# A change to a kernel

A Trainium2 kernel in raw Bass. Each change is traced through the code before it is run; then its result is given, and at the end why.

## The inputs

The reference program's inputs, by name, type and shape:

~~~text
r_dense: float32 [2048, 13]
r_sparse_idx: int32 [2048, 26]
L0_rec_emb_tables: float32 [26, 12500, 64]
L0_rec_dw1: float32 [13, 64]
L0_rec_db1: float32 [64]
L0_rec_dw2: float32 [64, 64]
L0_rec_db2: float32 [64]
L0_rec_ow1: float32 [2079, 512]
L0_rec_ob1: float32 [512]
L0_rec_ow2: float32 [512, 256]
L0_rec_ob2: float32 [256]
L0_rec_ow3: float32 [256, 128]
L0_rec_ob3: float32 [128]
L0_rec_ow4: float32 [128, 1]
L0_rec_ob4: float32 [1]
~~~

## The kernel

This version passes the check below.

~~~python
from contextlib import ExitStack
import numpy as np
import concourse.bass as bass
from concourse import mybir
F32 = mybir.dt.float32
I32 = mybir.dt.int32
U32 = mybir.dt.uint32
ALU = mybir.AluOpType
ACT = mybir.ActivationFunctionType
P = 128
TILES = 2
GROUPS = [(0, 4), (4, 8), (8, 12), (12, 13)]
def kernel_body(
    nc: bass.Bass,
    dense_t: bass.AP,
    idx: bass.AP,
    row_base: bass.AP,
    table: bass.AP,
    dw1: bass.AP,
    dw2: bass.AP,
    ow1: bass.AP,
    ow1_pairs: bass.AP,
    ow2: bass.AP,
    ow3: bass.AP,
    ow4: bass.AP,
    biases: bass.AP,
    ident: bass.AP,
    out: bass.AP,
    V: int,
):
    ND, B = dense_t.shape
    D = dw1.shape[1]
    H1, H2, H3 = ow1.shape[1], ow2.shape[1], ow3.shape[1]
    N = TILES * P
    MACROS = B // N
    NF = idx.shape[2] // TILES
    NP = NF // 2
    SLOTS = NF + 1
    NDELTA = (SLOTS - 1) // 2
    QUAD = 32
    PC = 3
    PR = SLOTS // PC * NDELTA
    M1, M2 = H1 // P, H2 // P
    CHUNK = 512
    COLS = TILES * NF
    assert SLOTS % PC == 0 and PR <= P and 2 * D == P and H3 == P and GROUPS[-1][1] == NP
    with ExitStack() as ctx:
        def sb(name, shape, dt=F32):
            return ctx.enter_context(nc.sbuf_tensor(name, shape, dt))
        def psum(name, shape):
            return ctx.enter_context(nc.psum_tensor(name, shape, F32))
        def sem(name):
            return ctx.enter_context(nc.semaphore(name))
        tr_ps = psum("tr_ps", [P, 2, CHUNK])
        l1_ps = psum("l1_ps", [P, 2, CHUNK])
        gram_ps = psum("gram_ps", [P, 2 * TILES, CHUNK])
        idx_raw = sb("idx_raw", [P, MACROS, COLS], I32)
        base_sb = sb("base_sb", [P, COLS], I32)
        wrap = sb("wrap", [P, MACROS, COLS])
        idx_f = sb("idx_f", [P, MACROS, COLS])
        all_rows = sb("all_rows", [P, (MACROS + 1) * COLS], U32)
        rows = sb("rows", [P, TILES, NF], U32)
        emb = sb("emb", [P, TILES, NP, 2 * D])
        feat = sb("feat", [P, QUAD, N])
        gram_b = sb("gram_b", [P, TILES, SLOTS + NDELTA, QUAD])
        pairs_b = sb("pairs_b", [P, TILES, SLOTS, NDELTA])
        pairs = sb("pairs", [PR, PC, N])
        dense_sb = sb("dense_sb", [ND, B])
        dense_h = sb("dense_h", [D, B])
        dense_e = sb("dense_e", [D, B])
        dw1_sb = sb("dw1_sb", [ND, D])
        dw2_sb = sb("dw2_sb", [D, D])
        w1_sb = sb("w1_sb", [P, NP, H1])
        w1d_sb = sb("w1d_sb", [D, H1])
        w1p_sb = sb("w1p_sb", [PR, PC, H1])
        w2_sb = sb("w2_sb", [P, M1, H2])
        w3_sb = sb("w3_sb", [P, M2, H3])
        w4_sb = sb("w4_sb", [P, 1])
        bias_sb = sb("bias_sb", [P, 10])
        ident_sb = sb("ident_sb", [P, P])
        h1 = sb("h1", [P, M1, N])
        h2 = sb("h2", [P, M2, N])
        h3 = sb("h3", [P, N])
        y = sb("y", [1, B])
        OB1, OB2, OB3 = 0, M1, M1 + M2
        DB1, DB2, OB4 = OB3 + 1, OB3 + 2, OB3 + 3
        idx_in = sem("idx_in")
        gather_turn = sem("gather_turn")
        gram_turn = sem("gram_turn")
        dense_w_in = sem("dense_w_in")
        ident_in = sem("ident_in")
        w1_in = [sem(f"w1_in{n}") for n in range(len(GROUPS))]
        w1x_in = sem("w1x_in")
        w234_in = sem("w234_in")
        gathered = [[sem(f"gathered{t}_{n}") for n in range(NP)] for t in range(TILES)]
        out_stored = sem("out_stored")
        idx_step = sem("idx_step")
        rows_done = sem("rows_done")
        rows_in = sem("rows_in")
        zeros_in = sem("zeros_in")
        gram_turned = sem("gram_turned")
        dve_evac = sem("dve_evac")
        h1_dve = sem("h1_dve")
        h2_dve = sem("h2_dve")
        h3_ready = sem("h3_ready")
        dense_h_ready = sem("dense_h_ready")
        dense_e_ready = sem("dense_e_ready")
        dense_in = sem("dense_in")
        act_evac = sem("act_evac")
        gram_ext = sem("gram_ext")
        pairs_picked = sem("pairs_picked")
        h1_act = sem("h1_act")
        h2_act = sem("h2_act")
        y_ready = sem("y_ready")
        dense1_done = sem("dense1_done")
        dense2_done = sem("dense2_done")
        transposed = sem("transposed")
        gram_done = sem("gram_done")
        pairs_done = sem("pairs_done")
        l1_done = sem("l1_done")
        l2_done = sem("l2_done")
        l3_done = sem("l3_done")
        l4_done = sem("l4_done")
        TR_A, TR_B = [1, 2, 3, 4], [5, 6, 7, 8]
        EV_A, EV_B = [1, 1, 2, 2], [3, 3, 5, 4]
        EV_PAIRS = [4, 5]
        TR_N, EV_N = 8, 5
        w1_dram = ow1[D:D + NP * P, :].rearrange("(k p) n -> p k n", p=P)
        block = ctx.enter_context(nc.Block())
        @block.sync
        def _(sp):
            sp.dma_start(idx_raw[:], idx).then_inc(idx_in, 16)
            sp.dma_start(base_sb[:], row_base).then_inc(idx_in, 16)
            sp.dma_start(ident_sb[:], ident).then_inc(ident_in, 16)
            for n, (a, b) in enumerate(GROUPS):
                sp.dma_start(w1_sb[:, a:b, :], w1_dram[:, a:b, :]).then_inc(w1_in[n], 16)
            sp.dma_start(w1d_sb[:], ow1[0:D, :]).then_inc(w1x_in, 16)
            sp.dma_start(w1p_sb[:], ow1_pairs.rearrange("(c r) n -> r c n", r=PR)).then_inc(w1x_in, 16)
            sp.dma_start(w2_sb[:], ow2.rearrange("(k p) n -> p k n", p=P)).then_inc(w234_in, 16)
            sp.dma_start(w3_sb[:], ow3.rearrange("(k p) n -> p k n", p=P)).then_inc(w234_in, 16)
            sp.dma_start(w4_sb[:], ow4).then_inc(w234_in, 16)
            sp.wait_ge(y_ready, MACROS)
            sp.dma_start(out.rearrange("b o -> o b"), y[:]).then_inc(out_stored, 16)
            sp.wait_ge(out_stored, 16)
        @block.gpsimd
        def _(pool):
            def gather(t):
                for k in range(NP):
                    for e in range(2):
                        c = 2 * k + e
                        pool.indirect_dma_start(
                            out=emb[:, t, k, e * D:(e + 1) * D], out_offset=None, in_=table,
                            in_offset=bass.IndirectOffsetOnAxis(ap=rows[:, t, c:c + 1], axis=0),
                        ).then_inc(gathered[t][k], 16)
            with pool.Fori(0, MACROS) as m:
                for t in range(TILES):
                    pool.wait_ge(rows_in, m * TILES + t + 1)
                    pool.sem_inc(gather_turn, 1)
                    gather(t)
        @block.vector
        def _(dve):
            def next_rows(m, t):
                nc.vector.tensor_copy(rows[:, t, :], all_rows[:, bass.ds(m * COLS + t * NF, NF)]).then_inc(rows_in, 1)
            dve.wait_ge(idx_in, 32)
            step = 0
            for a, b in ((0, 1), (1, MACROS)):
                r, w, f = idx_raw[:, a:b, :], wrap[:, a:b, :], idx_f[:, a:b, :]
                base = base_sb[:].rearrange("p (o c) -> p o c", o=1).to_broadcast([P, b - a, COLS])
                nc.vector.tensor_scalar(w, r, 0.0, float(V), ALU.is_lt, ALU.mult).then_inc(idx_step, 1)
                dve.wait_ge(idx_step, step + 1)
                nc.vector.tensor_tensor(f, r, w, ALU.add).then_inc(idx_step, 1)
                dve.wait_ge(idx_step, step + 2)
                nc.vector.tensor_scalar(w, f, 0.0, float(V - 1), ALU.max, ALU.min).then_inc(idx_step, 1)
                dve.wait_ge(idx_step, step + 3)
                nc.vector.tensor_tensor(all_rows[:, a * COLS:b * COLS].rearrange("p (m c) -> p m c", c=COLS),
                                        w, base, ALU.add).then_inc(rows_done, 1)
                step += 3
                if a == 0:
                    dve.wait_ge(rows_done, 1)
                    for t in range(TILES):
                        next_rows(0, t)
            nc.vector.memset(all_rows[:, MACROS * COLS:], 0).then_inc(rows_done, 1)
            nc.vector.memset(feat[0:D, SLOTS:QUAD, :], 0.0).then_inc(zeros_in, 1)
            def evac_features(m, t, n):
                a, b = GROUPS[n]
                cols = slice(t * P, (t + 1) * P)
                src = tr_ps[:, n % 2, 0:(b - a) * P].rearrange("p (k c) -> p k c", c=P)
                dve.wait_ge(transposed, m * TR_N + (TR_A, TR_B)[t][n])
                nc.vector.tensor_copy(feat[:, a:b, cols], src)
                nc.vector.tensor_copy(feat[0:D, NP + a:NP + b, cols], src[D:P]).then_inc(dve_evac, 1)
            def turn_gram(m, t):
                dve.wait_ge(gram_done, m * TILES + t + 1)
                src = gram_ps[:, 2 * t:2 * t + 2, :].rearrange("p k (j g) -> p g (k j)", g=QUAD)[:, 0:SLOTS, :]
                nc.vector.transpose(gram_b[:, t, 0:SLOTS, :], src).then_inc(gram_turned, 1)
            def small_layers(m):
                dve.wait_ge(l2_done, (m + 1) * M2)
                nc.vector.tensor_scalar(h2[:, 1, :], gram_ps[:, 1, 0:N], bias_sb[:, OB2 + 1:OB2 + 2], 0.0,
                                        ALU.add, ALU.max).then_inc(h2_dve, 1)
                dve.wait_ge(l3_done, m + 1)
                nc.vector.tensor_scalar(h3[:], gram_ps[:, 2, 0:N], bias_sb[:, OB3:OB3 + 1], 0.0,
                                        ALU.add, ALU.max).then_inc(h3_ready, 1)
            def body(m, before):
                evac_features(m, 0, 1)
                if before is not None:
                    small_layers(before)
                evac_features(m, 0, 3)
                next_rows(m + 1, 0)
                turn_gram(m, 0)
                evac_features(m, 1, 1)
                evac_features(m, 1, 3)
                next_rows(m + 1, 1)
                turn_gram(m, 1)
                dve.wait_ge(pairs_done, m * TILES + 2)
                nc.vector.tensor_copy(pairs[:, :, P:2 * P],
                                      tr_ps[0:PR, 1, 0:PC * P].rearrange("p (c b) -> p c b", b=P)).then_inc(dve_evac, 1)
                dve.wait_ge(l1_done, m * 2 + 2)
                for j in (2, 3):
                    last = nc.vector.tensor_scalar(h1[:, j, :], l1_ps[:, 1, (j - 2) * N:(j - 1) * N],
                                                   bias_sb[:, OB1 + j:OB1 + j + 1], 0.0, ALU.add, ALU.max)
                last.then_inc(h1_dve, 1)
            dve.wait_ge(dense_w_in, 4 * 16)
            dve.wait_ge(rows_done, 3)
            body(0, None)
            with dve.Fori(1, MACROS) as m:
                body(m, m - 1)
            small_layers(MACROS - 1)
        @block.scalar
        def _(act):
            act.dma_start(bias_sb[:], biases).then_inc(dense_w_in, 16)
            act.dma_start(dense_sb[:], dense_t).then_inc(dense_w_in, 16)
            act.dma_start(dw1_sb[:], dw1).then_inc(dense_w_in, 16)
            act.dma_start(dw2_sb[:], dw2).then_inc(dense_w_in, 16)
            act.wait_ge(dense_w_in, 4 * 16)
            for c in range(B // CHUNK):
                cols = slice(c * CHUNK, (c + 1) * CHUNK)
                act.wait_ge(dense1_done, c + 1)
                nc.scalar.activation(dense_h[:, cols], gram_ps[0:D, c, :], ACT.Relu,
                                     bias=bias_sb[0:D, DB1:DB1 + 1]).then_inc(dense_h_ready, 1)
            for c in range(B // CHUNK):
                cols = slice(c * CHUNK, (c + 1) * CHUNK)
                act.wait_ge(dense2_done, c + 1)
                nc.scalar.activation(dense_e[:, cols], gram_ps[0:D, c, :], ACT.Relu,
                                     bias=bias_sb[0:D, DB2:DB2 + 1]).then_inc(dense_e_ready, 1)
            act.wait_ge(dense_e_ready, B // CHUNK)
            def evac_features(m, t, n):
                a, b = GROUPS[n]
                cols = slice(t * P, (t + 1) * P)
                src = tr_ps[:, n % 2, 0:(b - a) * P].rearrange("p (k c) -> p k c", c=P)
                act.wait_ge(transposed, m * TR_N + (TR_A, TR_B)[t][n])
                nc.scalar.copy(feat[:, a:b, cols], src)
                nc.scalar.copy(feat[0:D, NP + a:NP + b, cols], src[D:P]).then_inc(act_evac, 1)
            def pick_pairs(m, t):
                act.wait_ge(gram_turned, m * TILES + t + 1)
                nc.scalar.copy(gram_b[:, t, SLOTS:SLOTS + NDELTA, SLOTS - NDELTA:SLOTS],
                               gram_b[:, t, 0:NDELTA, SLOTS - NDELTA:SLOTS]).then_inc(gram_ext, 1)
                act.wait_ge(gram_ext, m * TILES + t + 1)
                flat = gram_b[:, t, :, :].rearrange("p g f -> p (g f)")
                src = bass.AP(tensor=flat.tensor, offset=flat.offset + QUAD,
                              ap=[flat.ap[0], [QUAD + 1, SLOTS], [QUAD, NDELTA]])
                nc.scalar.copy(pairs_b[:, t, :, :], src).then_inc(pairs_picked, 1)
            def hidden2(m):
                act.wait_ge(l2_done, m * M2 + 1)
                nc.scalar.activation(h2[:, 0, :], gram_ps[:, 0, 0:N], ACT.Relu,
                                     bias=bias_sb[:, OB2:OB2 + 1]).then_inc(h2_act, 1)
            def result(m):
                act.wait_ge(l4_done, m + 1)
                nc.scalar.activation(y[0:1, bass.ds(m * N, N)], gram_ps[0:1, 3, 0:N], ACT.Identity,
                                     bias=bias_sb[0:1, OB4:OB4 + 1]).then_inc(y_ready, 1)
            def body(m, before):
                evac_features(m, 0, 0)
                nc.scalar.copy(feat[0:D, NF, :], dense_e[:, bass.ds(m * N, N)]).then_inc(dense_in, 1)
                if before is not None:
                    hidden2(before)
                evac_features(m, 0, 2)
                if before is not None:
                    result(before)
                pick_pairs(m, 0)
                evac_features(m, 1, 0)
                act.wait_ge(pairs_done, m * TILES + 1)
                nc.scalar.copy(pairs[:, :, 0:P],
                               tr_ps[0:PR, 0, 0:PC * P].rearrange("p (c b) -> p c b", b=P)).then_inc(act_evac, 1)
                evac_features(m, 1, 2)
                pick_pairs(m, 1)
                act.wait_ge(l1_done, m * 2 + 1)
                for j in (0, 1):
                    last = nc.scalar.activation(h1[:, j, :], l1_ps[:, 0, j * N:(j + 1) * N], ACT.Relu,
                                                bias=bias_sb[:, OB1 + j:OB1 + j + 1])
                last.then_inc(h1_act, 1)
            body(0, None)
            with act.Fori(1, MACROS) as m:
                body(m, m - 1)
            hidden2(MACROS - 1)
            result(MACROS - 1)
        @block.tensor
        def _(pe):
            pe.wait_ge(dense_w_in, 4 * 16)
            for c in range(B // CHUNK):
                nc.tensor.matmul(gram_ps[0:D, c, :], dw1_sb[:], dense_sb[:, c * CHUNK:(c + 1) * CHUNK],
                                 start=True, stop=True).then_inc(dense1_done, 1)
            for c in range(B // CHUNK):
                pe.wait_ge(dense_h_ready, c + 1)
                nc.tensor.matmul(gram_ps[0:D, c, :], dw2_sb[:], dense_h[:, c * CHUNK:(c + 1) * CHUNK],
                                 start=True, stop=True).then_inc(dense2_done, 1)
            pe.wait_ge(ident_in, 16)
            def transposes(m, t, n):
                evac = (act_evac, dve_evac)[n % 2]
                before = {(0, 0): 0, (0, 1): 0, (0, 2): EV_A[0], (0, 3): EV_A[1],
                          (1, 0): EV_A[2], (1, 1): EV_A[3], (1, 2): EV_PAIRS[0], (1, 3): EV_B[1]}[t, n]
                pe.wait_ge(evac, m * EV_N + before)
                a, b = GROUPS[n]
                for k in range(a, b):
                    pe.wait_ge(gathered[t][k], m * 32 + 32)
                    last = nc.tensor.transpose(tr_ps[:, n % 2, (k - a) * P:(k - a + 1) * P], emb[:, t, k, :],
                                               ident_sb[:])
                last.then_inc(transposed, 1)
            def layer1(w, x, first=False, last=False):
                for j in range(M1):
                    mm = nc.tensor.matmul(l1_ps[:, j // 2, (j % 2) * N:(j % 2 + 1) * N], w[:, j * P:(j + 1) * P], x,
                                          start=first and j % 2 == 0, stop=last, skip_group_check=True)
                    if last and j % 2 == 1:
                        mm.then_inc(l1_done, 1)
            def features1(m, a, b):
                for n, (ga, gb) in enumerate(GROUPS):
                    if max(a, ga) < min(b, gb):
                        pe.wait_ge((act_evac, dve_evac)[n % 2], m * EV_N + EV_B[n])
                    for k in range(max(a, ga), min(b, gb)):
                        layer1(w1_sb[:, k, :], feat[:, k, :])
            def gram(m, t):
                pe.sem_inc(gram_turn, 1)
                for j in range(QUAD):
                    for q in range(P // QUAD):
                        s = t * P + q * QUAD + j
                        c = j % 16 * QUAD
                        mm = nc.tensor.matmul(gram_ps[q * QUAD:(q + 1) * QUAD, 2 * t + j // 16, c:c + SLOTS],
                                              feat[0:D, :, s], feat[0:D, 0:SLOTS, s], start=True, stop=True)
                mm.then_inc(gram_done, 1)
            def turn_pairs(m, t):
                pe.wait_ge(pairs_picked, m * TILES + t + 1)
                pe.wait_ge((act_evac, dve_evac)[t], m * EV_N + EV_PAIRS[t] - 1)
                flat = pairs_b[:, t, :, :].rearrange("p f d -> p (f d)")
                for c in range(PC):
                    mm = nc.tensor.transpose(tr_ps[0:PR, t, c * P:(c + 1) * P], flat[:, c * PR:(c + 1) * PR],
                                             ident_sb[:])
                mm.then_inc(pairs_done, 1)
            def layer2(m):
                pe.wait_ge(h1_act, m + 1)
                pe.wait_ge(h1_dve, m + 1)
                for j in range(M2):
                    for k in range(M1):
                        mm = nc.tensor.matmul(gram_ps[:, j, 0:N], w2_sb[:, k, j * P:(j + 1) * P], h1[:, k, :],
                                              start=(k == 0), stop=(k == M1 - 1))
                    mm.then_inc(l2_done, 1)
            def layer3(m):
                pe.wait_ge(h2_act, m + 1)
                pe.wait_ge(h2_dve, m + 1)
                for k in range(M2):
                    mm = nc.tensor.matmul(gram_ps[:, 2, 0:N], w3_sb[:, k, :], h2[:, k, :],
                                          start=(k == 0), stop=(k == M2 - 1))
                mm.then_inc(l3_done, 1)
            def layer4(m):
                pe.wait_ge(h3_ready, m + 1)
                nc.tensor.matmul(gram_ps[0:1, 3, 0:N], w4_sb[:], h3[:], start=True, stop=True).then_inc(l4_done, 1)
            def body(m, before):
                transposes(m, 0, 0)
                transposes(m, 0, 1)
                if before is not None:
                    layer2(before)
                transposes(m, 0, 2)
                transposes(m, 0, 3)
                if before is not None:
                    layer3(before)
                pe.wait_ge(dense_in, m + 1)
                pe.wait_ge(act_evac, m * EV_N + EV_A[2])
                pe.wait_ge(dve_evac, m * EV_N + EV_A[3])
                gram(m, 0)
                if before is not None:
                    layer4(before)
                transposes(m, 1, 0)
                transposes(m, 1, 1)
                pe.wait_ge(h1_act, m)
                pe.wait_ge(h1_dve, m)
                layer1(w1d_sb[:], feat[0:D, NF, :], first=True)
                features1(m, 0, 4)
                turn_pairs(m, 0)
                features1(m, 4, 7)
                transposes(m, 1, 2)
                features1(m, 7, 10)
                transposes(m, 1, 3)
                features1(m, 10, 11)
                if before is not None:
                    pe.wait_ge(y_ready, m)
                pe.wait_ge(dve_evac, m * EV_N + EV_B[3])
                gram(m, 1)
                features1(m, 11, 12)
                turn_pairs(m, 1)
                features1(m, 12, 13)
                pe.wait_ge(dve_evac, m * EV_N + EV_PAIRS[1])
                for c in range(PC):
                    layer1(w1p_sb[:, c, :], pairs[:, c, :], last=(c == PC - 1))
            pe.wait_ge(zeros_in, 1)
            for s in w1_in:
                pe.wait_ge(s, 16)
            pe.wait_ge(w1x_in, 32)
            pe.wait_ge(w234_in, 48)
            body(0, None)
            with pe.Fori(1, MACROS) as m:
                body(m, m - 1)
            layer2(MACROS - 1)
            layer3(MACROS - 1)
            layer4(MACROS - 1)
def pair_rows(slots, deltas, emb_of_slot):
    n = len(emb_of_slot)
    number = {}
    for f in range(n):
        for g in range(f + 1, n):
            number[f, g] = len(number)
    order = []
    for s in range(slots):
        for d in range(1, deltas + 1):
            f, g = emb_of_slot[s], emb_of_slot[(s + d) % slots]
            order.append(number[min(f, g), max(f, g)])
    return order
def kernel(**inputs):
    import numpy as _np
    import concourse.bacc as _bacc
    from concourse import mybir as _mybir
    from concourse.bass_utils import run_bass_kernel_spmd as _run
    x = {k.removeprefix("L0_rec_"): _np.asarray(v) for k, v in inputs.items()}
    NF, V, D = x["emb_tables"].shape
    B = x["r_dense"].shape[0]
    NP, SLOTS = NF // 2, NF + 1
    macros = B // (TILES * P)
    idx = x["r_sparse_idx"].reshape(macros, TILES, P, NF).transpose(2, 0, 1, 3).reshape(P, macros, TILES * NF)
    emb_of_slot = [2 * k + 1 for k in range(NP)] + [2 * k + 2 for k in range(NP)] + [0]
    ow1_pairs = x["ow1"][SLOTS * D:][_np.array(pair_rows(SLOTS, NF // 2, emb_of_slot))]
    biases = _np.zeros((P, 10), _np.float32)
    biases[:, 0:4] = x["ob1"].reshape(4, P).T
    biases[:, 4:6] = x["ob2"].reshape(2, P).T
    biases[:, 6] = x["ob3"]
    biases[0:D, 7] = x["db1"]
    biases[0:D, 8] = x["db2"]
    biases[0, 9] = x["ob4"][0]
    row_base = _np.tile(_np.arange(NF, dtype=_np.int32) * V, (P, TILES))
    arrays = {
        "dense_t_dram": x["r_dense"].T,
        "idx_dram": idx,
        "row_base_dram": row_base,
        "table_dram": x["emb_tables"].reshape(NF * V, D),
        "dw1_dram": x["dw1"],
        "dw2_dram": x["dw2"],
        "ow1_dram": x["ow1"],
        "ow1_pairs_dram": ow1_pairs,
        "ow2_dram": x["ow2"],
        "ow3_dram": x["ow3"],
        "ow4_dram": x["ow4"],
        "biases_dram": biases,
        "ident_dram": _np.eye(P, dtype=_np.float32),
    }
    arrays = {k: _np.ascontiguousarray(v) for k, v in arrays.items()}
    nc = _bacc.Bacc("TRN2", target_bir_lowering=False, num_devices=1)
    args = [nc.dram_tensor(k, a.shape, _mybir.dt.from_np(a.dtype), kind="ExternalInput").ap()
            for k, a in arrays.items()]
    args.append(nc.dram_tensor("out_dram", (B, 1), F32, kind="ExternalOutput").ap())
    kernel_body(nc, *args, V)
    r = _run(nc, [arrays], core_ids=[0])
    return r.results[0]["out_dram"]
~~~

## The check

Each version is built for the chip and then run in the instruction-level simulator with its race detector on. The run must end, and the outputs must be finite and agree with the reference within bounds. A version can fail by a data race, a semaphore race, a deadlock, NaN or inf, wrong values, a read of memory that it has not written, or a refusal by the build. The simulator fills memory that was never written with NaN and refuses most reads of bytes that still belong to an earlier tile. The race detector takes semaphore waits and drains, with what follows from them, as order. Queue order serves between TensorE's matmuls and transposes, except in the row-tile case below; on another engine it does not order a compute instruction's write after an earlier compute instruction's read, whatever the distance. It also counts as data races, when nothing orders them, two engines on one PSUM bank and 32-partition quadrant, reads included; two matmuls from different row tiles of one tiling mode into one bank and quadrant; and two Pool instructions in which different Q7 cores both read or both write the same 16 partitions, the cores being counted from each operand's start partition. A wait on an engine's compute instruction covers its earlier compute instructions. Most reads of SBUF or PSUM bytes last written under another tensor's name are refused, padding included.

## Change 1, to the kernel above

~~~diff
--- before.py
+++ after.py
@@ -9,6 +9,7 @@
 ACT = mybir.ActivationFunctionType
 P = 128
 TILES = 2
+GRAM_PARTS = 8
 GROUPS = [(0, 4), (4, 8), (8, 12), (12, 13)]
 def kernel_body(
     nc: bass.Bass,
@@ -54,6 +55,7 @@
         tr_ps = psum("tr_ps", [P, 2, CHUNK])
         l1_ps = psum("l1_ps", [P, 2, CHUNK])
         gram_ps = psum("gram_ps", [P, 2 * TILES, CHUNK])
+        SMALL = 2
         idx_raw = sb("idx_raw", [P, MACROS, COLS], I32)
         base_sb = sb("base_sb", [P, COLS], I32)
         wrap = sb("wrap", [P, MACROS, COLS])
@@ -194,10 +196,10 @@
                 nc.vector.transpose(gram_b[:, t, 0:SLOTS, :], src).then_inc(gram_turned, 1)
             def small_layers(m):
                 dve.wait_ge(l2_done, (m + 1) * M2)
-                nc.vector.tensor_scalar(h2[:, 1, :], gram_ps[:, 1, 0:N], bias_sb[:, OB2 + 1:OB2 + 2], 0.0,
+                nc.vector.tensor_scalar(h2[:, 1, :], gram_ps[:, SMALL + 1, 0:N], bias_sb[:, OB2 + 1:OB2 + 2], 0.0,
                                         ALU.add, ALU.max).then_inc(h2_dve, 1)
                 dve.wait_ge(l3_done, m + 1)
-                nc.vector.tensor_scalar(h3[:], gram_ps[:, 2, 0:N], bias_sb[:, OB3:OB3 + 1], 0.0,
+                nc.vector.tensor_scalar(h3[:], gram_ps[:, SMALL, 0:N], bias_sb[:, OB3:OB3 + 1], 0.0,
                                         ALU.add, ALU.max).then_inc(h3_ready, 1)
             def body(m, before):
                 evac_features(m, 0, 1)
@@ -260,11 +262,11 @@
                 nc.scalar.copy(pairs_b[:, t, :, :], src).then_inc(pairs_picked, 1)
             def hidden2(m):
                 act.wait_ge(l2_done, m * M2 + 1)
-                nc.scalar.activation(h2[:, 0, :], gram_ps[:, 0, 0:N], ACT.Relu,
+                nc.scalar.activation(h2[:, 0, :], gram_ps[:, SMALL, 0:N], ACT.Relu,
                                      bias=bias_sb[:, OB2:OB2 + 1]).then_inc(h2_act, 1)
             def result(m):
                 act.wait_ge(l4_done, m + 1)
-                nc.scalar.activation(y[0:1, bass.ds(m * N, N)], gram_ps[0:1, 3, 0:N], ACT.Identity,
+                nc.scalar.activation(y[0:1, bass.ds(m * N, N)], gram_ps[0:1, SMALL + 1, 0:N], ACT.Identity,
                                      bias=bias_sb[0:1, OB4:OB4 + 1]).then_inc(y_ready, 1)
             def body(m, before):
                 evac_features(m, 0, 0)
@@ -313,8 +315,8 @@
                     last = nc.tensor.transpose(tr_ps[:, n % 2, (k - a) * P:(k - a + 1) * P], emb[:, t, k, :],
                                                ident_sb[:])
                 last.then_inc(transposed, 1)
-            def layer1(w, x, first=False, last=False):
-                for j in range(M1):
+            def layer1(w, x, first=False, last=False, outs=range(M1)):
+                for j in outs:
                     mm = nc.tensor.matmul(l1_ps[:, j // 2, (j % 2) * N:(j % 2 + 1) * N], w[:, j * P:(j + 1) * P], x,
                                           start=first and j % 2 == 0, stop=last, skip_group_check=True)
                     if last and j % 2 == 1:
@@ -325,15 +327,18 @@
                         pe.wait_ge((act_evac, dve_evac)[n % 2], m * EV_N + EV_B[n])
                     for k in range(max(a, ga), min(b, gb)):
                         layer1(w1_sb[:, k, :], feat[:, k, :])
-            def gram(m, t):
+            def gram_begins():
                 pe.sem_inc(gram_turn, 1)
-                for j in range(QUAD):
+            def gram(t, part):
+                n = QUAD // GRAM_PARTS
+                for j in range(part * n, (part + 1) * n):
                     for q in range(P // QUAD):
                         s = t * P + q * QUAD + j
                         c = j % 16 * QUAD
                         mm = nc.tensor.matmul(gram_ps[q * QUAD:(q + 1) * QUAD, 2 * t + j // 16, c:c + SLOTS],
                                               feat[0:D, :, s], feat[0:D, 0:SLOTS, s], start=True, stop=True)
-                mm.then_inc(gram_done, 1)
+                if part == GRAM_PARTS - 1:
+                    mm.then_inc(gram_done, 1)
             def turn_pairs(m, t):
                 pe.wait_ge(pairs_picked, m * TILES + t + 1)
                 pe.wait_ge((act_evac, dve_evac)[t], m * EV_N + EV_PAIRS[t] - 1)
@@ -342,55 +347,69 @@
                     mm = nc.tensor.transpose(tr_ps[0:PR, t, c * P:(c + 1) * P], flat[:, c * PR:(c + 1) * PR],
                                              ident_sb[:])
                 mm.then_inc(pairs_done, 1)
-            def layer2(m):
-                pe.wait_ge(h1_act, m + 1)
-                pe.wait_ge(h1_dve, m + 1)
-                for j in range(M2):
-                    for k in range(M1):
-                        mm = nc.tensor.matmul(gram_ps[:, j, 0:N], w2_sb[:, k, j * P:(j + 1) * P], h1[:, k, :],
-                                              start=(k == 0), stop=(k == M1 - 1))
-                    mm.then_inc(l2_done, 1)
+            def layer2(m, j):
+                if j == 0:
+                    pe.wait_ge(h1_act, m + 1)
+                    pe.wait_ge(h1_dve, m + 1)
+                for k in range(M1):
+                    mm = nc.tensor.matmul(gram_ps[:, SMALL + j, 0:N], w2_sb[:, k, j * P:(j + 1) * P], h1[:, k, :],
+                                          start=(k == 0), stop=(k == M1 - 1))
+                mm.then_inc(l2_done, 1)
             def layer3(m):
                 pe.wait_ge(h2_act, m + 1)
                 pe.wait_ge(h2_dve, m + 1)
                 for k in range(M2):
-                    mm = nc.tensor.matmul(gram_ps[:, 2, 0:N], w3_sb[:, k, :], h2[:, k, :],
+                    mm = nc.tensor.matmul(gram_ps[:, SMALL, 0:N], w3_sb[:, k, :], h2[:, k, :],
                                           start=(k == 0), stop=(k == M2 - 1))
                 mm.then_inc(l3_done, 1)
             def layer4(m):
                 pe.wait_ge(h3_ready, m + 1)
-                nc.tensor.matmul(gram_ps[0:1, 3, 0:N], w4_sb[:], h3[:], start=True, stop=True).then_inc(l4_done, 1)
+                nc.tensor.matmul(gram_ps[0:1, SMALL + 1, 0:N], w4_sb[:], h3[:], start=True, stop=True).then_inc(l4_done, 1)
             def body(m, before):
                 transposes(m, 0, 0)
                 transposes(m, 0, 1)
                 if before is not None:
-                    layer2(before)
+                    layer2(before, 0)
                 transposes(m, 0, 2)
                 transposes(m, 0, 3)
                 if before is not None:
-                    layer3(before)
+                    layer2(before, 1)
                 pe.wait_ge(dense_in, m + 1)
                 pe.wait_ge(act_evac, m * EV_N + EV_A[2])
                 pe.wait_ge(dve_evac, m * EV_N + EV_A[3])
-                gram(m, 0)
+                gram_begins()
+                gram(0, 0)
+                gram(0, 1)
+                if before is not None:
+                    layer3(before)
+                gram(0, 2)
+                gram(0, 3)
                 if before is not None:
                     layer4(before)
-                transposes(m, 1, 0)
-                transposes(m, 1, 1)
+                gram(0, 4)
+                gram(0, 5)
                 pe.wait_ge(h1_act, m)
                 pe.wait_ge(h1_dve, m)
                 layer1(w1d_sb[:], feat[0:D, NF, :], first=True)
+                gram(0, 6)
+                gram(0, 7)
+                transposes(m, 1, 0)
+                transposes(m, 1, 1)
                 features1(m, 0, 4)
                 turn_pairs(m, 0)
                 features1(m, 4, 7)
                 transposes(m, 1, 2)
-                features1(m, 7, 10)
+                features1(m, 7, 9)
                 transposes(m, 1, 3)
-                features1(m, 10, 11)
+                features1(m, 9, 10)
                 if before is not None:
                     pe.wait_ge(y_ready, m)
                 pe.wait_ge(dve_evac, m * EV_N + EV_B[3])
-                gram(m, 1)
+                gram_begins()
+                for n in range(GRAM_PARTS):
+                    gram(1, n)
+                    if n < M1:
+                        layer1(w1_sb[:, 10, :], feat[:, 10, :], outs=[n])
                 features1(m, 11, 12)
                 turn_pairs(m, 1)
                 features1(m, 12, 13)
@@ -405,7 +424,8 @@
             body(0, None)
             with pe.Fori(1, MACROS) as m:
                 body(m, m - 1)
-            layer2(MACROS - 1)
+            layer2(MACROS - 1, 0)
+            layer2(MACROS - 1, 1)
             layer3(MACROS - 1)
             layer4(MACROS - 1)
 def pair_rows(slots, deltas, emb_of_slot):
~~~

### Trace

1. Hunks in order.
- `GRAM_PARTS = 8` is a new constant.
- `SMALL = 2` is a bank index into `gram_ps`.
- DVE `small_layers`: the h2 read moves from bank index 1 to 3; the h3 read stays at 2.
- ACT `hidden2`: bank 0 becomes 2; `result` stays at 3.
- PE `layer1` gains `outs`, with default `range(M1)`.
- `gram(m, t)` splits into `gram_begins()` (`gram_turn`) and `gram(t, part)`, four j values each; `gram_done` comes on part 7.
- `layer2(m, j)` covers one output half, in bank 2 + j; layer3 is in bank 2 and layer4 in bank 3.
- PE `body` is reordered: the second half of layer2 takes layer3's old place; layer3 and layer4 go between gram parts; the dense layer1 goes inside gram 0; feature 10 is spread over gram 1.
- The tail calls layer2 twice.

2. Do the gram parts cover the same matmuls? `n = QUAD // GRAM_PARTS` is 4, so part 0 takes j 0..3 and part 7 takes j 28..31. Over eight parts j runs 0..31 once. Banks are `2 * t + j // 16`, so tile 0 uses 0 and 1, and tile 1 uses 2 and 3. `if part == GRAM_PARTS - 1` gives one `gram_done` per tile, and `gram_begins()` is called twice per body, as the old two calls did. Coverage is unchanged.

3. Does layer2 in banks 2 and 3 overwrite the previous tile 1 gram before DVE has read it? The reader is `turn_gram(m, 1)`, which increments `gram_turned`. ACT's `pick_pairs(m, 1)` waits for `gram_turned` and later increments `pairs_picked`. PE's `turn_pairs(m, 1)` has `pe.wait_ge(pairs_picked, m * TILES + t + 1)`, which precedes the next body's layer2 on PE. Ordered.

4. Do small-layer accesses meet in one bank? ACT `hidden2` reads bank 2 after `l2_done` reaches m*2+1, which is the j = 0 half, while PE writes j = 1 into bank 3. DVE reads bank 3 after (m+1)*2. Layer3 rewrites bank 2 after `h2_act` and `h2_dve`, so both reads are over. Layer4 writes bank 3 after `h3_ready`, which follows DVE's bank 2 read. `result` reads bank 3 and increments `y_ready`; gram 1 sits behind `pe.wait_ge(y_ready, m)`. Gram 0 writes only banks 0 and 1, so nothing collides with it.

5. Does the new place of layer3 leave its waiters able to proceed? Body 0 has `before` None, so the first instance is m = 1, before = 0. PE now runs, in order: transposes(0,0), transposes(0,1), layer2(0, 0), transposes(0,2), transposes(0,3), layer2(0, 1), `pe.wait_ge(dense_in, m + 1)`, `pe.wait_ge(act_evac, m * EV_N + EV_A[2])`, `pe.wait_ge(dve_evac, m * EV_N + EV_A[3])`, `gram_begins()`, gram(0,0), gram(0,1), and only then layer3(0).

The DVE body's order is outside the altered lines: `evac_features(m, 0, 1)`, then `small_layers(before)`, then `evac_features(m, 0, 3)`.

6. Values at m = 1. DVE increments `dve_evac` five times in body 0: evac (0,1), (0,3), (1,1), (1,3) and the pairs copy. So the count enters m = 1 at 5. `evac_features(1, 0, 1)` takes it to 6. `small_layers(0)` waits for `l2_done` 2; both layer2 halves have been issued, and their inputs `h1_act` 1 and `h1_dve` 1 came from body 0, so it passes and writes h2. Next is `dve.wait_ge(l3_done, m + 1)` with m = 0, so 1 is needed.

`l3_done` is incremented only in layer3. PE stands at `pe.wait_ge(dve_evac, m * EV_N + EV_A[3])`, where EV_A[3] is 2, so it needs 7. The seventh increment is `evac_features(1, 0, 3)`, which is behind DVE's `l3_done` wait. PE waits for DVE's seventh evacuation; DVE waits for PE's layer3.

7. Can anything else break the cycle? `dve_evac` is incremented only by DVE; ACT uses `act_evac`. `l3_done` has no other source. Each engine's block executes its waits in program order, so DVE cannot skip to the later evacuation. In the former code layer3 stood before the `dve_evac` wait, so the cycle did not exist. The loop does have a trip m = 1: `for a, b in ((0, 1), (1, MACROS))` slices a non-empty second range only for MACROS of at least 2, and DVE, ACT and PE all loop from 1. The cycle holds on every schedule.

8. Does the ACT side hold another cycle? `hidden2` needs `l2_done` 1, available. `evac_features(1, 0, 2)` brings `act_evac` to 7, satisfying PE's 5 + 2. `result(0)` then waits for `l4_done`, which PE would reach after gram parts 2 and 3; ACT owes PE nothing more before that. No second cycle there; ACT merely stalls behind the first.

9. Does body 0 fail earlier? The dense `layer1(..., first=True)` follows `dense_in`, and h1 waits are for 0. Its start flags clear only `l1_ps` banks, which gram does not use. transposes(1,0) and (1,1) still follow the gram waits on EV_A[2] and EV_A[3]. Feature 10 belongs to group (8, 12); `features1(m, 7, 9)` has already waited for `act_evac` EV_B[2] = 5, and transposes(1,2) precede it. `outs=[n]` for n 0..3 covers all four outputs with start false, after the dense start. Features 0..9, 10, 11 and 12 each occur once. K=64 gram matmuls and K=128 layer1 matmuls write separate PSUM tensors. Nothing stops body 0.

10. Weighing: banks, counts and feature coverage all close. The certain fault is the PE/DVE circular wait at m = 1: `dve_evac` 7 against `l3_done` 1. No race was found ahead of it. The forecast is that the run stalls in the second macro and ends as a deadlock.

Verdict before the run: it deadlocks (chance of passing: 2 in 100).

### Result

The version deadlocked.

~~~text
DeadlockException: Deadlock detected!
simulate(): machine quiescent with 6 timeline(s) still parked — deadlock:
  Core 0: PE waits for DVE, DVE waits for PE.
  The program has branches, so an instruction said to be still to come may never run.
  Core 0: PE is stuck at I-975 (EventSemaphore, just before kernel.py:338): dve_evac (Sem143) is 6 and must be >= 7. DVE I-300 (TensorCopy, kernel.py:192) adds 1 on each pass of its loop, and DVE is stuck in that loop at I-306; 4 more instructions would add to it.
  Core 0: DVE is stuck at I-306 (TensorScalarPtr, kernel.py:202): l3_done (Sem163) is 0 and must be >= 1. PE I-1011 (Matmult, kernel.py:362) would add 1, but comes 35 instructions after I-975, where PE is stuck; 1 more instruction would add to it.
  Core 0: ACT is stuck at I-1412 (FusedRegOps, just before kernel.py:269): l4_done (Sem164) is 0 and must be >= 1. PE I-1045 (Matmult, kernel.py:367) would add 1, but comes 68 instructions after I-975, where PE is stuck; 1 more instruction would add to it.
  Core 0: SP is stuck at I-65 (DMACopy, kernel.py:145): y_ready (Sem155) is 0 and must be >= 8. ACT I-446 (Activation, kernel.py:269) would add 1, but comes 1 instruction after I-1412, where ACT is stuck; 1 more instruction would add to it.
  Core 0: PL is stuck at I-79 (EventSemaphore, just before kernel.py:153): rows_in (Sem140) is 4 and must be >= 5. DVE I-312 (TensorCopy, kernel.py:165) would add 1, but comes 5 instructions after I-306, where DVE is stuck; 1 more instruction would add to it.
~~~

## Trying a fix

Steps 5 to 7 found this fault. PE's stop, `dve_evac` 6 needing 7, is the `EV_A[3]` wait of step 6; DVE's stop, `l3_done` 0 needing 1, is inside `small_layers(before)`. DVE must make its second tile 0 evacuation before waiting for the moved layer3.

~~~diff
--- before.py
+++ after.py
@@ -204,8 +204,8 @@
             def body(m, before):
                 evac_features(m, 0, 1)
-                if before is not None:
-                    small_layers(before)
                 evac_features(m, 0, 3)
                 next_rows(m + 1, 0)
+                if before is not None:
+                    small_layers(before)
                 turn_gram(m, 0)
                 evac_features(m, 1, 1)
~~~

The seventh `dve_evac` increment now needs only transposes(1, 0, 3), so PE passes to gram 0 and layer3, then `small_layers` releases layer4. Counts per body stay the same. `turn_gram(m, 0)` still follows, and ACT's `result` needs only layer4. Small-layer reads use banks 2 and 3 while gram 0 writes 0 and 1, and gram 1 waits for `y_ready`. The remaining risk is a race that the deadlock hid. Chance of passing: 93 in 100.

The patched version passed the check.

The run confirms that the patched order ends without deadlock, race or wrong values; a chip was not tried. The patch cures the fault. It gives up the former place of `small_layers`: the second half of h2 and h3 now come after tile 0's last DVE evacuation and `next_rows(m + 1, 0)`, where before they came ahead of both. Moving `layer3(before)` back before the `dve_evac` wait would also break the cycle, but undoes part of the interleaving.

## Why change 1 failed

An order built from semaphore waits must have no cycle through the engines' program orders, as the code shows. Before the change DVE had the same order, but layer3 was issued before the gram waits. Its own needs do not depend on layer3: `h2_dve` comes before DVE's `l3_done` wait, and `hidden2` waits only for `l2_done`.

A chip would hang too (not run): the Trainium skill's page on debugging hangs lists an unsatisfiable set of semaphore waits as a cause.

The trace in hindsight. Steps 5 to 7 decided it and hold. Step 8's reading that ACT merely stalls at `l4_done` is borne out by the message. On the trip count, step 7 argued only that a trip m = 1 exists; SP's wait for `y_ready` >= 8 shows MACROS is 8. The bank orders of steps 3 and 4 were closed by their quoted waits; the patched version keeps that PSUM layout and passed. The trace named no second fault, and the run showed none.

To carry over. When a producer is moved later in one engine's stream, past a wait on another engine, check in that other engine's stream, edited or not, whether the increment waited for comes after a wait that depends on the moved producer, directly or through further engines.
